# A change to a kernel

A Trainium2 kernel in raw Bass. Each change is traced through the code before it is run; then its result is given, and at the end why.

## The inputs

The reference program's inputs, by name, type and shape:

~~~text
x: float32 [128, 32, 256]
ctx_1024: float32 [128, 257, 256]
L0_xattn_Wq: float32 [256, 256]
L0_xattn_bq: float32 [256]
L0_xattn_Wk: float32 [256, 256]
L0_xattn_bk: float32 [256]
L0_xattn_Wv: float32 [256, 256]
L0_xattn_bv: float32 [256]
L0_xattn_Wo: float32 [256, 256]
L0_xattn_bo: float32 [256]
L0_attn_q_w: float32 [256, 256]
L0_attn_q_b: float32 [256]
L0_attn_k_w: float32 [256, 256]
L0_attn_k_b: float32 [256]
L0_attn_v_w: float32 [256, 256]
L0_attn_v_b: float32 [256]
L0_attn_o_w: float32 [256, 256]
L0_attn_o_b: float32 [256]
L0_attn_qn_scale: float32 [256]
L0_attn_kn_scale: float32 [256]
L0_ffn_gate_w: float32 [256, 8]
L0_ffn_gate_b: float32 [8]
L0_ffn_w1: float32 [8, 256, 1024]
L0_ffn_b1: float32 [8, 1024]
L0_ffn_w2: float32 [8, 1024, 256]
L0_ffn_b2: float32 [8, 256]
~~~

## The kernel

This version passes the check below. Parts that the changes do not touch are left out, as marked.

~~~python
from contextlib import ExitStack
import numpy as np
import concourse.bass as bass
from concourse import mybir
F32 = mybir.dt.float32
F32R = mybir.dt.float32r
BF16 = mybir.dt.bfloat16
I32 = mybir.dt.int32
ALU = mybir.AluOpType
ACT = mybir.ActivationFunctionType
AX = mybir.AxisListType
P = 128
B, L, D = 128, 32, 256
S = 257
SE = S + 1
SM = 256
H, HD = 16, 16
C = D // P
TB = P // L
T = B * L // P
HH = H // C
# ... lines 22 to 61 left out
def build(nc, a, out):
    ctx = ExitStack()
    with ctx:
# ... lines 65 to 79 left out
        b_q, b_k, b_v = (sb(n, [P, C]) for n in ("b_q", "b_k", "b_v"))
# ... lines 81 to 92 left out
        xq, xn, xnT, qT = sb("xq", [P, D]), sb("xn", [P, D]), sb("xnT", [P, C, P]), sb("qT", [P, C, P])
# ... lines 94 to 97 left out
        probT = sb("probT", [P, C, 2, HH * L])
# ... lines 99 to 105 left out
        qbd2 = sb("qbd2", [P, C, HH, P])
        v2 = sb("v2", [P, D])
        th, tabs, sneg = (sb(n, [P, 2 * D]) for n in ("th", "tabs", "sneg"))
        wbd = sb("wbd", [P, H, P])
# ... lines 110 to 119 left out
        seen = sb("seen", [P, E], BF16)
# ... lines 121 to 136 left out
        sh_c = shared[:, 0:C * P].rearrange("p (c n) -> p c n", c=C)
        spare = score[:, 1, 0:C * P]
        spare_c = spare.rearrange("p (c n) -> p c n", c=C)
        counts = gather[:, 0, 0, 0:E]
        sh_pair = shared[:, :].rearrange("p (c g n) -> p c g n", c=C, g=2)
        names = """const_in wq_in wkv_in weights_in bf_consts scaled zeroed klast_done vlast_done last_ps
            xq_in xr_in xn_stat xn_pow xn_done qt_ps xnT_done q_ps qT_done qbd_in
# ... lines 144 to 154 stand in the diff
        s = {n: sem(n) for n in names}
        ctx_in = [sem("ctx_in0"), sem("ctx_in1")]
        block = ctx.enter_context(nc.Block())
        def settle(eng):
            eng.sem_inc(s["settled"], 1)
# ... lines 160 to 170 stand in the diff
            return i <= T - 2, i <= T - 1, 1 <= i <= T, 2 <= i
        def pairs(x):
            return x[:, :].rearrange("p (h d o) -> p h d o", d=HD // 2, o=2)
        def sines(o):
# ... lines 175 to 180 stand in the diff
                sp.wait_ge(s["ctx_parts"], floor0(TB * t + 2 * r - 2))
                b = TB * t + 2 * r
                for c in range(C):
                    sp.dma_start(ctxT[:, r, c], a["ctxT"][c * P:(c + 1) * P, bass.ds(b, 2), :]).then_inc(ctx_in[r], 16)
            def load_x(dst, t, done):
                sp.dma_start(dst[:, :], a["x"][bass.ds(P * t, P), :]).then_inc(s[done], 16)
            def send_diag(src, dst, done):
                for h in range(HH):
                    sp.dma_start(dst(h), src(h)).then_inc(s[done], 16)
            def send_queries(t):
                sp.wait_ge(s["qT_done"], t + 1)
                settle(sp)
                sp.wait_ge(s["qbd_parts"], floor0(TB * t))
                settle(sp)
                send_diag(lambda h: qT[HD * h:HD * (h + 1), :, :].rearrange("p c (j q) -> p c j q", j=TB),
                          lambda h: qbd[HD * h:HD * (h + 1), :, :, h, :], "qbd_in")
            load_x(xq, 0, "xq_in")
            sp.dma_start(const[:, :], a["const"]).then_inc(s["const_in"], 16)
            sp.dma_start(wq[:], a["Wq"].rearrange("(c p) n -> p c n", c=C)).then_inc(s["wq_in"], 16)
            load_ctx(0, 0)
            sp.dma_start(b_q[:, :], a["bq"].rearrange("(c p) -> p c", c=C),
                         allow_slow_non_contiguous=True).then_inc(s["wq_in"], 16)
            load_ctx(0, 1)
            sp.wait_ge(s["zeroed"], 1)
            send_queries(0)
            def load_weights():
                for dst, src in ((qn, "qn"), (kn, "kn")):
                    sp.dma_start(dst[:, :], a[src].rearrange("(c p) -> p c", c=C),
                                 allow_slow_non_contiguous=True).then_inc(s["weights_in"], 16)
                for dst, src in ((aqk[:, :, 0:D], "q_w"), (aqk[:, :, D:2 * D], "k_w"), (av[:], "v_w"), (wo[:], "Wo"),
                                 (ao[:], "o_w"), (gw[:], "gate_w")):
                    sp.dma_start(dst, a[src].rearrange("(c p) n -> p c n", c=C)).then_inc(s["weights_in"], 16)
                for dst, src in ((r_o[:, :], "bo"), (r_v2[:, :], "v_b"), (r_o2[:, :], "o_b"),
                                 (r_qk[:, 0:D], "q_b"), (r_qk[:, D:2 * D], "k_b"), (r_g[:, :], "gate_b")):
# ... lines 215 to 223 stand in the diff
                    load_x(xr, 0, "xr_in")
                if once(i, 1):
                    sp.wait_ge(s["slots_init"], 2)
                    for n in range(E * CAP // P):
                        sp.dma_start(slots[n * P:(n + 1) * P, :], row[:, :]).then_inc(s["slots_zero"], 16)
                if s1 and xa:
                    sp.wait_ge(s["x1_done"], i)
# ... lines 231 to 236 stand in the diff
                    if once(i, 1):
                        sp.wait_ge(s["zeroed"], 3)
                    sp.wait_ge(s["qkT_done"], i)
                    send_diag(lambda h: qkT[HD * h:HD * (h + 1), 0:C, :],
                              lambda h: qbd2[HD * h:HD * (h + 1), :, h, :], "qbd2_in")
                if s2:
                    sp.wait_ge(s["x2_done"], i - 1)
                    sp.dma_start(out[bass.ds(P * (i - 2), P), :], row[:, D:2 * D]).then_inc(s["x2_out"], 16)
            tiles(loop=sp.Fori, body=body)
            sp.wait_ge(s["sent"], 16 * T)
            def load_rows(e, r):
                sp.dma_start(ra[:, r, :], slots[bass.ds(CAP * e, P), :]).then_inc(s[f"ra_in{r}"], 16)
                sp.dma_start(rb[:, r, :], slots[bass.ds(CAP * e + P, CR), :]).then_inc(s[f"ra_in{r}"], 16)
            def load_expert(e, r):
                sp.dma_start(w1[:, r], a["w1"][bass.ds(e, 1), :, :].rearrange("a (c p) f -> p (a c) f", c=C)
                             ).then_inc(s[f"w1_in{r}"], 16)
                sp.dma_start(w2[:, r], a["w2"][bass.ds(e, 1), :, :].rearrange("a (t p) d -> p (a t) d", t=FT)
# ... lines 254 to 256 left out
            with sp.Fori(0, E // 2 - 1) as i:
                for r in range(2):
                    sp.wait_ge(s["et_ps"], 2 * i + r + 1)
                    settle(sp)
                    load_expert(2 * i + r + 2, r)
                    sp.wait_ge(s[f"fin_out{r}"], 32 * i + 32)
                    load_rows(2 * i + r + 2, r)
            for r in range(2):
                sp.wait_ge(s[f"fin_out{r}"], 32 * (E // 2))
            sp.wait_ge(s["x2_out"], 16 * T)
        @block.tensor
        def _(pe):
# ... lines 269 to 277 left out
            def transpose_queries(t):
                pe.wait_ge(s["xn_done"], t + 1)
                for c in range(C):
                    last = nc.tensor.transpose(sh_c[:, c], xn[:, c * P:(c + 1) * P], k["ident"])
                last.then_inc(s["qt_ps"], 1)
            def project_queries(t):
# ... lines 284 to 287 left out
                last.then_inc(s["q_ps"], 1)
# ... lines 289 to 307 left out
            def scores(t, j):
# ... lines 309 to 312 left out
                if j == 0 and (not isinstance(t, int) or t >= 2):
                    pe.wait_ge(s["v2_done"], t - 1)
# ... lines 315 to 351 left out
            def last_probs(t):
                pe.wait_ge(s["plast_done"], TB * (t + 1))
                for c in range(C):
                    for g in range(2):
                        last = mm(sh_c[:, c], k["spread"][:, g * P:(g + 1) * P],
                                  plast[:, 2 * c + g, :, :].rearrange("p j q -> p (j q)"), start=g == 0, stop=g == 1)
                last.then_inc(s["ll_ps"], 1)
            def project_out(x, w, ready, t, done):
# ... lines 360 to 362 left out
                last.then_inc(s[done], 1)
            def transpose_rows(x, ready, t, done, to):
# ... lines 365 to 367 left out
                last.then_inc(s[done], 1)
            def project_qk(t):
                if once(t):
# ... lines 371 to 376 left out
                last.then_inc(s["qk_ps"], 1)
            def project_v2(t):
# ... lines 379 to 383 left out
                last.then_inc(s["v2_ps"], 1)
            def transpose_qk(t):
                pe.wait_ge(s["rope_done"], t + 1)
                for c in range(2 * C):
                    last = nc.tensor.transpose(shared[:, c * P:(c + 1) * P], qk[:, c * P:(c + 1) * P], k["ident"])
                last.then_inc(s["qkt_ps"], 1)
            def scores2(t):
                pe.wait_ge(s["qbd2_in"], 16 * HH * (t + 1))
                for c in range(C):
                    for j in range(TB):
                        last = mm(shared[32 * j:32 * j + 32, c * D:(c + 1) * D], qkT[:, C + c, 32 * j:32 * j + 32],
# ... lines 395 to 401 stand in the diff
                                  wbd[:, 8 * c + 2 * g:8 * c + 2 * g + 2, :].rearrange("p h n -> p (h n)"),
                                  start=True, stop=True)
                last.then_inc(s["sm_ps"], 1)
            def weighted_values2(t):
                pe.wait_ge(s["v2_done"], t + 1)
                for c in range(C):
                    for g in range(4):
                        last = mm(shared[32 * g:32 * g + 32, c * D:(c + 1) * D], v2[:, c * P + 32 * g:c * P + 32 * g + 32],
                                  wbd[:, 8 * c + 2 * g:8 * c + 2 * g + 2, :].rearrange("p h n -> p (h n)"),
# ... lines 411 to 417 left out
            def positions(t):
                pe.wait_ge(s["oh_done"], t + 1)
                pe.wait_ge(s["seen_done"], t + 1)
                pe.wait_ge(s["ext_step"], min(2 * t + 6, 2 * T) if isinstance(t, int) else 2 * t + 6)
# ... lines 422 to 428 left out
            def spare_free(xa, t, j):
                if xa:
# ... lines 431 to 433 left out
            turn("qT_done", 1)
            pe.wait_ge(s["wq_in"], 32)
# ... lines 436 to 441 left out
            def body(i):
                q, xa, s1, s2 = stages(i)
                t1, t2 = i - 1, i - 2
                if not isinstance(i, int):
                    reader[:] = "logit_done", i - 2
                t3 = (t2 - 1) if not isinstance(i, int) or i >= 3 else None
                between = {
                    (0, 0): lambda: (t3 is not None and positions(t3),
                                     s1 and (turn("att_tmp", t1 + 1), last_probs(t1))),
                    (0, 1): s2 and (lambda: (turn("relu_done", t2 + 1), scores2(t2))),
                    (0, 2): s1 and (lambda: (turn("x1_step", 3 * t1 + 1), project_out(att, wo, "att_done", t1, "o1_ps"))),
                    (0, 3): q and (lambda: (turn("xnT_done", i + 2), transpose_queries(i + 1))),
                    (1, 0): q and (lambda: (turn("qT_done", i + 2), project_queries(i + 1))),
                    (1, 1): s1 and (lambda: (spare_free(xa, i, 1), transpose_rows(y1, "y1_done", t1, "y1t_ps", spare_c))),
                    (1, 2): s2 and (lambda: (turn("sm_step", 2 * (t2 + 1)), weight_sums(t2))),
                    (1, 3): s2 and (lambda: (turn("ext2_step", 2 * (t2 + 1)), weighted_values2(t2))),
                    (2, 0): s1 and (lambda: (turn("qk_done", t1 + 1), project_qk(t1))),
                    (2, 2): s2 and (lambda: (turn("x2_step", 3 * t2 + 1), project_out(att2, ao, "att2_done", t2, "o2_ps"))),
                    (2, 3): s1 and (lambda: (turn("qkT_done", t1 + 1), transpose_qk(t1))),
                    (3, 0): s2 and (lambda: (turn("y2T_done", t2 + 1), transpose_rows(row, "y2_done", t2, "y2t_ps", sh_c))),
                    (3, 1): s2 and (lambda: (turn("logit_done", t2 + 1), gate(t2))),
                    (3, 2): s1 and (lambda: (spare_free(xa, i, 3), project_v2(t1))),
                }
                def short(j, place):
                    if between.get((j, place)):
                        between[j, place]()
                for j in range(TB):
                    ahead = xa and (j < TB - 1 or q)
                    ta, ja = (i, j + 1) if j < TB - 1 else (i + 1, 0)
                    if xa:
                        scores(i, j)
                    short(j, 0)
                    if ahead:
                        keys(ta, ja)
                    short(j, 1)
                    if ahead:
                        values(ta, ja)
                    short(j, 2)
                    if xa:
                        transpose_probs(i, j)
                    short(j, 3)
                    if xa:
                        weighted_values(i, j)
# ... lines 485 to 530 left out
        def _(act):
            af = nc.scalar.activation
# ... lines 533 to 540 left out
                    act.dma_start(w2[:, r], a["w2"][r, :, :].rearrange("(t p) d -> p t d", t=FT)).then_inc(s[f"w1_in{r}"], 16)
                act.dma_start(b1[:], a["b1"].rearrange("e (t p) -> p e t", t=FT),
                              allow_slow_non_contiguous=True).then_inc(s["ffb_in"], 16)
                act.dma_start(b2[:], a["b2"].rearrange("e (c p) -> p e c", c=C),
                              allow_slow_non_contiguous=True).then_inc(s["ffb_in"], 16)
# ... lines 546 to 551 stand in the diff
                for c in range(C):
                    act.wait_ge(s["max_done"], 2 * b + c + 1)
                    for g in range(2):
                        m = 2 * c + g
                        last = af(prob[:, m, :], score[:, m, 0:S], ACT.Exp, bias=nmx[:, m:m + 1], scale=1.0,
                                  accum_out=esum[:, m:m + 1])
                    last.then_inc(s["exp_done"], 1)
            def keys(t, j):
# ... lines 560 to 562 left out
                for c in range(C):
                    last = af(kT[:, j % 2, HI, c, 0:SM], kps[:, c, :], ACT.Identity, bias=b_k[:, c:c + 1], scale=1.0)
                last.then_inc(s["k_evac"], 1)
            def context_hi(t, j):
                b, r, g = TB * t + j, j // 2, j % 2
                act.wait_ge(ctx_in[r], 16 * C * (t + 1))
                act.wait_ge(s["v_done"], floor0(b - 1))
                af(ctx_p[:, g, HI, :, :], ctxT[:, r, :, g, 0:SM], ACT.Copy).then_inc(s["ctx_hi"], 1)
            def queries_hi(t, j):
                b = TB * t + j
                if j == 0:
                    act.wait_ge(s["qbd_in"], 16 * HH * (t + 1))
                act.wait_ge(s["s_done"], floor0(2 * (b - 1)))
                af(qbd_p[:, j % 2, HI, :, :], qbd[:, :, j, :, :].rearrange("p c h q -> p c (h q)"), ACT.Copy
                   ).then_inc(s["qbd_hi"], 1)
            def values(t, j):
# ... lines 579 to 581 left out
                af(vv[:, j % 2], vps[:, :, :], ACT.Copy).then_inc(s["v_evac"], 1)
            def probsT(t, j):
                b = TB * t + j
                act.wait_ge(s["pt_done"], 2 * b + 2)
                af(probT[:, 1, :, :].rearrange("p n x -> p (n x)"), score[:, 2, :], ACT.Copy).then_inc(s["ptb_evac"], 1)
            def squares(t):
                act.wait_ge(s["y1_done"], t + 1)
                act.wait_ge(s["rms_step"], t)
# ... lines 590 to 603 stand in the diff
                af(ex[:, :], logit[:, :], ACT.Exp, bias=nlm[:, 0:1], scale=1.0, accum_out=se[:, 0:1]).then_inc(s["ex_done"], 1)
            def weight_hi(part, full):
                af(part, full, ACT.Copy).then_inc(s["wparts_hi"], 1)
# ... lines 607 to 612 stand in the diff
            for c in range(C):
                last = af(klast[:, c, :], shared[:, c * P:(c + 1) * P], ACT.Identity, bias=b_k[:, c:c + 1], scale=1.0)
            last.then_inc(s["klast_done"], 1)
            act.wait_ge(s["klast_done"], 1)
            af(klast_p[:, HI], klast[:, :, :], ACT.Copy).then_inc(s["klast_hi"], 1)
            context_hi(0, 1)
            keys(0, 0)
            queries_hi(0, 0)
            values(0, 0)
            def body(i):
                q, xa, s1, s2 = stages(i)
                t1, t2 = i - 1, i - 2
                for j in range(TB):
                    ahead = xa and (j < TB - 1 or q)
                    ta, ja = (i, j + 1) if j < TB - 1 else (i + 1, 0)
                    if j == 0 and once(i):
                        load_experts()
                    if j == 3 and once(i):
                        act.wait_ge(s["scaled"], 2 * C)
                        weight_hi(aqk_p[:, HI, 0], aqk[:, 0, :])
                        weight_hi(aqk_p[:, HI, 1], aqk[:, 1, :])
                        weight_hi(av_p[:, HI], av[:, :, :])
                    if j == 3 and s2:
                        copy_rows(y2T[:, :, :], sh_c, "y2t_ps", t2, "y2T_done")
                    if xa:
                        exps(i, j)
                    if ahead:
                        keys(ta, ja)
                    if j == 0 and s2:
                        sigmoid_tanh(t2)
# ... lines 643 to 662 stand in the diff
                        act.wait_ge(s["qbd2_in"], 16 * HH * t1)
                        copy_rows(qkT[:, :, :].rearrange("p c n -> p (c n)"), shared[:, :], "qkt_ps", t1, "qkT_done")
            tiles(loop=act.Fori, body=body)
            hps = [score[:, m, 0:3 * CAP].rearrange("p (f n) -> p f n", f=3) for m in range(3)]
            act.wait_ge(s["ffb_in"], 32)
            def hidden(e):
                act.wait_ge(s["eo_ps"], e)
                for f in range(FT):
                    if f % 3 == 0:
                        act.wait_ge(s["h_ps"], 3 * e + f // 3 + 1)
                    af(hid[:, f, :], hps[f // 3][:, f % 3, :], ACT.Gelu_apprx_tanh,
                       bias=b1[:, bass.ds(e, 1), f:f + 1].rearrange("p a b -> p (a b)"), scale=1.0).then_inc(s["hid_done"], 1)
# ... lines 675 to 678 left out
        def _(dve):
            v = nc.vector
            v.memset(qbd[:], 0.0).then_inc(s["zeroed"], 1)
            v.memset(kT[:, :, :, :, SM:SE].bitcast(F32), 0.0).then_inc(s["zeroed"], 1)
            def setup(j):
                if j == 0:
                    v.memset(qbd2[:], 0.0).then_inc(s["zeroed"], 1)
                    v.memset(wbd[:], 0.0).then_inc(s["zeroed"], 1)
                if j == 1:
# ... lines 688 to 690 left out
                    v.tensor_copy(ones_bf[:, :], k["ones"]).then_inc(s["bf_consts"], 1)
                    dve.wait_ge(s["slots_init"], 1)
                    v.tensor_copy(row[:, 2 * D + 1:ROW], k["sentinel"]).then_inc(s["slots_init"], 1)
                if j == 2:
                    dve.wait_ge(s["weights_in"], 16 * 14)
                    for c in range(C):
                        v.tensor_scalar(aqk[:, c, 0:D], aqk[:, c, 0:D], qn[:, c:c + 1], None, ALU.mult
                                        ).then_inc(s["scaled"], 1)
                        v.tensor_scalar(aqk[:, c, D:2 * D], aqk[:, c, D:2 * D], kn[:, c:c + 1], None, ALU.mult
# ... lines 700 to 710 left out
            def norm_x(t):
                dve.wait_ge(s["xq_in"], 16 * (t + 1))
                norm_stats(xq[:, :], "q", "xn_stat", 3 * t)
                dve.wait_ge(s["xn_pow"], t)
                v.tensor_scalar(ve["q"][:, :], mv["q"][:, 1:2], 1e-5, None, ALU.add).then_inc(s["xn_stat"], 1)
            def norm_x_apply(t):
                dve.wait_ge(s["xn_pow"], t + 1)
                dve.wait_ge(s["qt_ps"], t)
                v.tensor_scalar(xn[:, :], xq[:, :], mv["q"][:, 0:1], rstd["q"][:, 0:1], ALU.subtract, ALU.mult
                                ).then_inc(s["xn_done"], 1)
# ... lines 721 to 723 left out
            def keys_lo(t, j):
                b = TB * t + j
                dve.wait_ge(s["k_evac"], b + 1)
                for c in range(C):
# ... lines 728 to 739 stand in the diff
                    dve.wait_ge(s["s_done"], 2 * b + c + 1)
                    v.tensor_reduce(nmx[:, 2 * c:2 * c + 2], score[:, 2 * c:2 * c + 2, 0:S], AX.X, ALU.max, negate=True
                                    ).then_inc(s["max_done"], 1)
            def normalise(t, j):
                b = TB * t + j
                for c in range(C):
# ... lines 746 to 748 left out
                    for g in range(2):
                        m = 2 * c + g
                        last = v.tensor_scalar(prob[:, m, :], prob[:, m, :], rsum[:, m:m + 1], None, ALU.mult)
# ... lines 752 to 756 left out
            def extract(t):
                dve.wait_ge(s["pv_done"], TB * (t + 1))
                v.tensor_scalar(att[:, :, :], gather[:, :, 0, :], k["even"], None, ALU.mult).then_inc(s["ext_step"], 1)
                dve.wait_ge(s["ext_step"], 2 * t + 1)
                v.scalar_tensor_tensor(att[:, :, :], gather[:, :, 1, :], k["odd"], att[:, :, :], ALU.mult, ALU.add
                                       ).then_inc(s["ext_step"], 1)
            def attended(t):
                dve.wait_ge(s["att_tmp"], t + 1)
                dve.wait_ge(s["ext_step"], 2 * t + 2)
                for c in range(C):
                    last = v.scalar_tensor_tensor(att[:, c, :], alast[:, c, :], b_v[:, c:c + 1], att[:, c, :],
                                                  ALU.add, ALU.add)
                last.then_inc(s["att_done"], 1)
            def last_values(t):
                dve.wait_ge(s["ll_ps"], t + 1)
                v.tensor_tensor(alast[:, :, :].rearrange("p c (j q) -> p (c j) q", j=TB),
                                shared[:, 0:C * P].rearrange("p (x q) -> p x q", q=L),
                                vlast[:, bass.ds(t, 1), :, :].rearrange("p a c j -> p (a c j)").unsqueeze(2)
                                .to_broadcast([P, C * TB, L]), ALU.mult).then_inc(s["att_tmp"], 1)
            def residual1(t):
# ... lines 777 to 779 left out
                v.tensor_tensor(x1[:, :], shared[:, 0:D], xr[:, :], ALU.add).then_inc(s["x1_step"], 1)
            def residual1_stats(t):
# ... lines 782 to 787 left out
                v.tensor_scalar(ve["1"][:, :], mv["1"][:, 1:2], 1e-5, None, ALU.add).then_inc(s["x1_done"], 1)
            def norm1(t):
                dve.wait_ge(s["x1_pow"], t + 1)
                v.tensor_scalar(y1[:, :], x1[:, :], mv["1"][:, 0:1], rstd["1"][:, 0:1], ALU.subtract, ALU.mult
                                ).then_inc(s["y1_done"], 1)
            def evac_qk(t):
                dve.wait_ge(s["qk_ps"], t + 1)
                dve.wait_ge(s["rrms_done"], t + 1)
                v.scalar_tensor_tensor(qk[:, :], shared[:, :], rrms[:, 0:1], r_qk[:, :], ALU.mult, ALU.add
                                       ).then_inc(s["qk_done"], 1)
                dve.wait_ge(s["qk_done"], t + 1)
                v.tensor_tensor(qkc[:, :].rearrange("p (h d) -> p h d", d=HD), qk[:, :].rearrange("p (h d) -> p h d", d=HD),
                                k["cos"].unsqueeze(1).to_broadcast([P, 2 * H, HD]), ALU.mult).then_inc(s["qkc_done"], 1)
                v.tensor_tensor(pairs(qks)[:, :, :, 1], pairs(qk)[:, :, :, 0], sines(1), ALU.mult).then_inc(s["qks_odd"], 1)
            def rope_add(t):
                dve.wait_ge(s["qkc_done"], t + 1)
                dve.wait_ge(s["qks_done"], t + 1)
                dve.wait_ge(s["qks_odd"], t + 1)
                v.tensor_tensor(qk[:, :], qkc[:, :], qks[:, :], ALU.add).then_inc(s["rope_done"], 1)
# ... lines 807 to 821 stand in the diff
                dve.wait_ge(s["sm_step"], 2 * t + 1)
                v.scalar_tensor_tensor(ssum[:, :, :], sh_pair[:, :, 1, :], k["odd"], ssum[:, :, :], ALU.mult, ALU.add
                                       ).then_inc(s["sm_step"], 1)
            def inverse2(t):
                dve.wait_ge(s["sm_step"], 2 * t + 2)
                v.reciprocal(ssum[:, :, :], ssum[:, :, :]).then_inc(s["ssum_done"], 1)
            def extract2(t):
                dve.wait_ge(s["pv2_ps"], t + 1)
                v.tensor_scalar(att2[:, :, :], sh_pair[:, :, 0, :], k["even"], None, ALU.mult).then_inc(s["ext2_step"], 1)
                dve.wait_ge(s["ext2_step"], 2 * t + 1)
                v.scalar_tensor_tensor(att2[:, :, :], sh_pair[:, :, 1, :], k["odd"], att2[:, :, :], ALU.mult, ALU.add
# ... lines 833 to 835 left out
                v.tensor_tensor(att2[:, :, :], att2[:, :, :], ssum[:, :, :], ALU.mult).then_inc(s["att2_done"], 1)
            def residual2(t):
                dve.wait_ge(s["o2_ps"], t + 1)
                if once(t):
# ... lines 840 to 842 left out
                v.tensor_tensor(row[:, D:2 * D], shared[:, 0:D], x1b[:, :], ALU.add).then_inc(s["x2_step"], 1)
            def residual2_stats(t):
# ... lines 845 to 850 left out
                v.tensor_scalar(ve["2"][:, :], mv["2"][:, 1:2], 1e-5, None, ALU.add).then_inc(s["x2_done"], 1)
            def norm2(t):
                dve.wait_ge(s["x2_pow"], t + 1)
                v.tensor_scalar(row[:, 0:D], row[:, D:2 * D], mv["2"][:, 0:1], rstd["2"][:, 0:1], ALU.subtract, ALU.mult
                                ).then_inc(s["y2_done"], 1)
            def logits(t):
                dve.wait_ge(s["g_ps"], t + 1)
                v.tensor_tensor(logit[:, :], shared[:, 0:E], r_g[:, :], ALU.add).then_inc(s["route_step"], 1)
                dve.wait_ge(s["route_step"], 5 * t + 1)
                v.tensor_reduce(nlm[:, :], logit[:, :], AX.X, ALU.max, negate=True).then_inc(s["logit_done"], 1)
            def choose(t):
# ... lines 862 to 864 left out
                v.tensor_scalar(pr[:, :], ex[:, :], rse[:, 0:1], None, ALU.mult).then_inc(s["route_step"], 1)
# ... lines 866 to 868 left out
                v.scalar_tensor_tensor(eqr[:, :], pr[:, :], row[:, 2 * D:2 * D + 1], k["rank"], ALU.is_equal, ALU.mult
# ... lines 870 to 875 left out
            def position(t):
                dve.wait_ge(s["cum_ps"], t + 1)
                dve.wait_ge(s["oh_done"], t + 1)
                v.tensor_tensor(cumoh[:, :], counts, oh[:, :], ALU.mult).then_inc(s["cum_read"], 1)
                v.tensor_tensor(seen[:, :], seen[:, :], oh[:, :], ALU.add).then_inc(s["seen_done"], 1)
                dve.wait_ge(s["cum_read"], t + 1)
                v.tensor_reduce(pos[:, :], cumoh[:, :], AX.X, ALU.add).then_inc(s["pos_done"], 1)
# ... lines 883 to 890 stand in the diff
                          shared[:, C * P:2 * C * P].rearrange("p (c t j) -> p c t j", c=C, j=TB)).then_inc(s["vlast_done"], 1)
            dve.wait_ge(s["wkv_in"], 16 * 5)
            keys_lo(0, 0)
            def body(i):
                q, xa, s1, s2 = stages(i)
                t1, t2 = i - 1, i - 2
                for j in range(TB):
                    if j == 0 and s1:
                        extract(t1)
                    if xa:
# ... lines 901 to 908 stand in the diff
                        norm1(t1)
                    if j == 2 and s1:
                        evac_qk(t1)
                    if xa:
                        normalise(i, j)
                    if j == 0:
                        if s1:
# ... lines 916 to 947 stand in the diff
                    if j == 2 and s2:
                        residual2_stats(t2)
                        norm2(t2)
                    if once(i):
                        setup(j)
            tiles(loop=dve.Fori, body=body)
            position(T - 1)
            dps = shared[:, 0:C * CAP]
            ops_ = score[:, 3, 0:C * CAP].rearrange("p (c n) -> p c n", c=C)
            def expert(i, r):
# ... lines 958 to 961 left out
                for c in range(C):
                    last = v.tensor_scalar(eo[:, c, :], ops_[:, c, :], b2_of(e, c), None, ALU.add)
# ... lines 964 to 966 left out
                v.scalar_tensor_tensor(fa[:, r, :], kps[:, 0, :], ra[:, r, 2 * D:2 * D + 1], ra[:, r, D:2 * D],
                                       ALU.mult, ALU.add)
                v.scalar_tensor_tensor(fb[:, r, :], vps[0:CR, 0, :], rb[:, r, 2 * D:2 * D + 1], rb[:, r, D:2 * D],
                                       ALU.mult, ALU.add).then_inc(s["fin_done"], 1)
# ... lines 971 to 979 left out
        def _(pool):
            g = nc.gpsimd
            def power(n, ready, count, t, done):
                pool.wait_ge(s[ready], count)
                g.tensor_tensor(rstd[n][:, :], ve[n][:, :], k["mhalf"], ALU.pow).then_inc(s[done], 1)
# ... lines 985 to 998 left out
            def rows_parts(t):
                pool.wait_ge(s["y1T_done"], t + 1)
                pool.wait_ge(s["v2_ps"], t)
# ... lines 1002 to 1006 left out
            def last_prob(t, j):
# ... lines 1008 to 1011 left out
                g.tensor_tensor(plast[:, :, j, :], k["diag"].unsqueeze(1).to_broadcast([P, MT, L]),
                                prob[:, :, SM:S].to_broadcast([P, MT, L]), ALU.mult).then_inc(s["plast_done"], 1)
            def residual_bias(t):
                pool.wait_ge(s["xr_in"], 16 * (t + 1))
                g.tensor_tensor(xr[:, :], xr[:, :], r_o[:, :], ALU.add).then_inc(s["xrb_done"], 1)
            def rms(t):
                pool.wait_ge(s["sq_done"], t + 1)
                settle(pool)
                g.tensor_scalar(mse[:, :], msq[:, :], 1e-8, None, ALU.add).then_inc(s["rms_step"], 1)
                pool.wait_ge(s["rms_step"], t + 1)
                g.tensor_tensor(rrms[:, :], mse[:, :], k["mhalf"], ALU.pow).then_inc(s["rrms_done"], 1)
            def rope_sin(t):
                pool.wait_ge(s["qk_done"], t + 1)
                g.tensor_tensor(pairs(qks)[:, :, :, 0], pairs(qk)[:, :, :, 1], sines(0), ALU.mult).then_inc(s["qks_done"], 1)
            def residual_bias2(t):
                pool.wait_ge(s["y1_done"], t + 1)
                pool.wait_ge(s["x2_step"], floor0(3 * (t - 1) + 1))
                g.tensor_tensor(x1b[:, :], x1[:, :], r_o2[:, :], ALU.add).then_inc(s["x1b_done"], 1)
            def slot_numbers(t):
                pool.wait_ge(s["top_done"], t + 1)
                settle(pool)
                g.tensor_scalar(first[:, :], top[:, :], -float(CAP), float(E * CAP - 1), ALU.mult, ALU.add
                                ).then_inc(s["slot_step"], 1)
                g.tensor_scalar(token[:, :], away[:, :], -float(E * CAP), None, ALU.add).then_inc(s["slot_step"], 1)
# ... lines 1036 to 1039 left out
                g.tensor_tensor(slot[:, :], first[:, :], pos[:, :], ALU.add).then_inc(s["slot_step"], 1)
# ... lines 1041 to 1044 left out
                g.tensor_scalar(kept[:, :], pos[:, :], float(CAP), off[:, 0:1], ALU.is_le, ALU.mult).then_inc(s["slot_step"], 1)
                pool.wait_ge(s["slot_step"], 7 * t + 6)
                g.tensor_tensor(slotf[:, :], kept[:, :], away[:, :], ALU.add).then_inc(s["slot_step"], 1)
# ... lines 1048 to 1051 left out
                g.tensor_scalar(away[:, :], away[:, :], float(P), None, ALU.add).then_inc(s["away_done"], 1)
                pool.wait_ge(s["slot_done"], t + 1)
                pool.wait_ge(s["away_done"], t + 2)
            def send(t):
                if once(t):
# ... lines 1057 to 1063 left out
            power("q", "xn_stat", 3, 0, "xn_pow")
# ... lines 1065 to 1069 left out
            pool.wait_ge(s["zeroed"], 2)
            pool.wait_ge(s["klast_parts"], 1)
            last_key(0, 0)
            queries_lo(0, 0)
            def body(i):
                q, xa, s1, s2 = stages(i)
                t1, t2 = i - 1, i - 2
# ... lines 1077 to 1084 stand in the diff
                        rope_sin(t1)
                    if xa and j < TB - 1:
                        queries_lo(i, j + 1)
                    if xa:
                        last_prob(i, j)
                    if xa and q and j == TB - 1:
                        queries_lo(i + 1, 0)
                    if xa and (j < 2 or q):
# ... lines 1093 to 1103 stand in the diff
                        slot_numbers(t2)
                        send(t2)
            tiles(loop=pool.Fori, body=body)
            with pool.Fori(0, E // 2) as i:
# ... lines 1108 to 1115 left out
def kernel(x, ctx_1024, L0_xattn_Wq, L0_xattn_bq, L0_xattn_Wk, L0_xattn_bk, L0_xattn_Wv, L0_xattn_bv, L0_xattn_Wo,
# ... lines 1117 to 1122 left out
    arrays = {
        "x": np.asarray(x).reshape(B * L, D), "ctxT": ctxT, "lastT": ctxT[:, :, S - 1], "const": constants(),
        "Wq": np.asarray(L0_xattn_Wq).T, "Wk": np.asarray(L0_xattn_Wk).T, "Wv": np.asarray(L0_xattn_Wv).T,
        "Wo": np.asarray(L0_xattn_Wo).T, "q_w": np.asarray(L0_attn_q_w).T, "k_w": np.asarray(L0_attn_k_w).T,
        "v_w": np.asarray(L0_attn_v_w).T, "o_w": np.asarray(L0_attn_o_w).T,
# ... lines 1128 to 1140 left out
~~~

## The check

Each version is built for the chip and then run in the instruction-level simulator with its race detector on. The run must end, and the outputs must be finite and agree with the reference within bounds. A version can fail by a data race, a semaphore race, a deadlock, NaN or inf, wrong values, a read of memory that it has not written, or a refusal by the build. The simulator fills memory that was never written with NaN and refuses most reads of bytes that still belong to an earlier tile.

## Change 1, to the kernel above

~~~diff
--- before.py
+++ after.py
@@ -144,11 +144,11 @@
             k_done k_evac klast_cp v_done v_evac s_done max_done exp_done rsum_done norm_done plast_done
             pt_done pta_evac ptb_evac pv_done ll_ps ext_step att_done
             xrb_done o1_ps x1_step x1_done x1_pow y1_done sq_done rms_step rrms_done x1b_done y1t_ps y1T_done
-            qk_ps qk_done qkc_done qks_done qks_odd rope_done v2_ps v2_done qkt_ps qkT_done qbd2_in s2_ps sig_done
+            qk_ps qk_done qkc_done qks_done qks_odd rope_done v2_ps v2_done qkt_ps qkT_done qbd2_in s2_ps sig01_done sig23_done
             sm_ps sm_step ssum_done pv2_ps ext2_step att2_done o2_ps x2_step x2_done x2_pow y2_done x2_out
             y2t_ps y2T_done g_ps route_step logit_done ex_done oh_done cum_ps pos_step cum_read seen_done pos_done
             slot_step slot_done sent slots_init slots_zero away_done top_done att_tmp
-            th_done relu_done sneg_exp
+            th_done relu_done tabs_done tabs_one sneg_exp
             ra_in0 ra_in1 w1_in0 w1_in1 ffb_in dt_ps dt_evac h_ps hid_done eo_ps eo_done et_ps fin_done fin_out0 fin_out1
             wparts_hi wparts_done klast_hi klast_parts ctx_hi ctx_parts qbd_hi qbd_parts k_lo y1T_hi y1T_parts
             settled""".split()
@@ -160,11 +160,10 @@
         def tiles(*, loop, body):
             for i in range(3):
                 body(i)
-            with loop(3, T - 1) as i:
+            with loop(3, T - 2) as i:
                 body(i)
-            body(T - 1)
-            body(T)
-            body(T + 1)
+            for i in range(T - 2, T + 2):
+                body(i)
         def stages(i):
             if not isinstance(i, int):
                 return True, True, True, True
@@ -175,6 +174,17 @@
             return k["sin"].rearrange("p (d o) -> p d o", o=2)[:, :, o].unsqueeze(1).to_broadcast([P, 2 * H, HD // 2])
         def once(t, n=0):
             return isinstance(t, int) and t == n
+        def norms_ahead(i):
+            return not isinstance(i, int) or i <= T - 3
+        def sigmoid_blocks(eng, t, batches, done):
+            if once(t):
+                eng.wait_ge(s["zeroed"], 4)
+            eng.wait_ge(s["sneg_exp"], t + 1)
+            eng.wait_ge(s["tabs_one"], t + 1)
+            for j in batches:
+                b = slice(32 * j, 32 * j + 32)
+                eng.tensor_tensor(wbd[b, :, b], tabs[b, :].rearrange("p (h q) -> p h q", h=H),
+                                  sneg[b, :].rearrange("p (h q) -> p h q", h=H), ALU.mult).then_inc(s[done], 1)
         @block.sync
         def _(sp):
             def load_ctx(t, r):
@@ -215,9 +225,10 @@
                     sp.dma_start(dst, a[src].partition_broadcast(P)).then_inc(s["weights_in"], 16)
             def body(i):
                 q, xa, s1, s2 = stages(i)
+                if once(i):
+                    sp.wait_ge(s["xn_done"], 1)
+                    load_x(xq, 1, "xq_in")
                 if q:
-                    sp.wait_ge(s["xn_done"], i + 1)
-                    load_x(xq, i + 1, "xq_in")
                     load_ctx(i + 1, 0)
                 if once(i):
                     load_weights()
@@ -231,6 +242,9 @@
                     load_x(xr, i, "xr_in")
                 if q:
                     load_ctx(i + 1, 1)
+                if norms_ahead(i):
+                    sp.wait_ge(s["xn_done"], i + 2)
+                    load_x(xq, i + 2, "xq_in")
                 if q:
                     send_queries(i + 1)
                 if s1:
@@ -395,7 +409,8 @@
                                   qbd2[:, c, :, 32 * j:32 * j + 32], start=True, stop=True)
                 last.then_inc(s["s2_ps"], 1)
             def weight_sums(t):
-                pe.wait_ge(s["sig_done"], TB * (t + 1))
+                pe.wait_ge(s["sig01_done"], 2 * (t + 1))
+                pe.wait_ge(s["sig23_done"], 2 * (t + 1))
                 for c in range(C):
                     for g in range(4):
                         last = mm(shared[32 * g:32 * g + 32, c * D:(c + 1) * D], k["ones"][:, 0:32],
@@ -546,6 +561,12 @@
             def copy_rows(dst, src, ready, t, done):
                 act.wait_ge(s[ready], t + 1)
                 af(dst, src, ACT.Copy).then_inc(s[done], 1)
+            def queries(t):
+                act.wait_ge(s["q_ps"], t + 1)
+                act.wait_ge(s["qbd_in"], 16 * HH * t)
+                for c in range(C):
+                    last = af(qT[:, c, :], sh_c[:, c], ACT.Identity, bias=b_q[:, c:c + 1], scale=1.0)
+                last.then_inc(s["qT_done"], 1)
             def exps(t, j):
                 b = TB * t + j
                 act.wait_ge(s["plast_done"], b)
@@ -590,14 +611,17 @@
                 af(sq[:, :], y1[:, :], ACT.Square, scale=float(1 / np.sqrt(D)), accum_out=msq[:, 0:1]).then_inc(s["sq_done"], 1)
             def sigmoid_tanh(t):
                 act.wait_ge(s["s2_ps"], t + 1)
-                act.wait_ge(s["sig_done"], TB * t)
+                act.wait_ge(s["sig01_done"], 2 * t)
+                act.wait_ge(s["sig23_done"], 2 * t)
                 af(th[:, :], shared[:, :], ACT.Tanh, scale=float(SCALE / 2)).then_inc(s["th_done"], 1)
                 af(sneg[:, :], shared[:, :], ACT.Relu, scale=-1.0).then_inc(s["relu_done"], 1)
             def sigmoid_exp(t):
                 act.wait_ge(s["th_done"], t + 1)
                 act.wait_ge(s["relu_done"], t + 1)
-                af(tabs[:, :], th[:, :], ACT.Abs)
+                af(tabs[:, :], th[:, :], ACT.Abs).then_inc(s["tabs_done"], 1)
                 af(sneg[:, :], sneg[:, :], ACT.Exp, scale=float(-SCALE)).then_inc(s["sneg_exp"], 1)
+                act.wait_ge(s["tabs_done"], t + 1)
+                af(tabs[:, :], tabs[:, :], ACT.Identity, bias=k["ones"][:, 0:1], scale=1.0).then_inc(s["tabs_one"], 1)
             def gate_exp(t):
                 act.wait_ge(s["logit_done"], t + 1)
                 act.wait_ge(s["route_step"], floor0(5 * t))
@@ -607,6 +631,8 @@
             act.wait_ge(s["wkv_in"], 16 * 5)
             weight_hi(wk_p[:, HI], wk[:, :, :])
             copy_rows(xnT[:, :, :], sh_c, "qt_ps", 0, "xnT_done")
+            act.wait_ge(s["wq_in"], 32)
+            queries(0)
             weight_hi(wv_p[:, HI], wv[:, :, :])
             context_hi(0, 0)
             act.wait_ge(s["last_ps"], 1)
@@ -643,20 +669,21 @@
                     if j == 1 and s1:
                         squares(t1)
                         copy_rows(y1T[:, :, :], spare_c, "y1t_ps", t1, "y1T_done")
-                    if ahead and j < 3:
-                        queries_hi(ta, ja)
+                    if j == 1 and q:
+                        queries(i + 1)
                     if j == 3 and s2:
                         gate_exp(t2)
                     if ahead:
+                        queries_hi(ta, ja)
                         values(ta, ja)
-                    if ahead and j == 3:
-                        queries_hi(ta, ja)
-                    if xa and (j < 2 or q):
+                    if xa and j < 3 and (j < 2 or q):
                         context_hi(*((i, j + 2) if j < 2 else (i + 1, j - 2)))
                     if j == 0 and s2:
                         sigmoid_exp(t2)
                     if xa:
                         probsT(i, j)
+                    if xa and j == 3 and q:
+                        context_hi(i + 1, 1)
                     if j == 0 and q:
                         copy_rows(xnT[:, :, :], sh_c, "qt_ps", i + 1, "xnT_done")
                     if j == 2 and s1:
@@ -728,12 +755,6 @@
                     last = v.scalar_tensor_tensor(kT[:, j % 2, LO, c, 0:SM], kps[:, c, :], b_k[:, c:c + 1],
                                                   kT[:, j % 2, HI, c, 0:SM].bitcast(F32), ALU.add, ALU.subtract)
                 last.then_inc(s["k_lo"], 1)
-            def queries(t):
-                dve.wait_ge(s["q_ps"], t + 1)
-                dve.wait_ge(s["qbd_in"], 16 * HH * t)
-                for c in range(C):
-                    last = v.tensor_scalar(qT[:, c, :], sh_c[:, c], b_q[:, c:c + 1], None, ALU.add)
-                last.then_inc(s["qT_done"], 1)
             def maxima(t, j):
                 b = TB * t + j
                 for c in range(C):
@@ -807,15 +828,6 @@
             def evac_v2(t):
                 dve.wait_ge(s["v2_ps"], t + 1)
                 v.tensor_tensor(v2[:, :], spare, r_v2[:, :], ALU.add).then_inc(s["v2_done"], 1)
-            def sigmoid_blocks(t, batches):
-                if once(t):
-                    dve.wait_ge(s["zeroed"], 4)
-                dve.wait_ge(s["sneg_exp"], t + 1)
-                for j in batches:
-                    b = slice(32 * j, 32 * j + 32)
-                    v.scalar_tensor_tensor(wbd[b, :, b], tabs[b, :].rearrange("p (h q) -> p h q", h=H), 1.0,
-                                           sneg[b, :].rearrange("p (h q) -> p h q", h=H), ALU.add, ALU.mult
-                                           ).then_inc(s["sig_done"], 1)
             def sums2(t):
                 dve.wait_ge(s["sm_ps"], t + 1)
                 v.tensor_scalar(ssum[:, :, :], sh_pair[:, :, 0, :], k["even"], 2e-8, ALU.mult, ALU.add).then_inc(s["sm_step"], 1)
@@ -883,8 +895,6 @@
             norm_x(0)
             norm_x_apply(0)
             weight_lo(wk_p[:, LO], wk[:, :, :], wk_p[:, HI], 1)
-            dve.wait_ge(s["wq_in"], 32)
-            queries(0)
             weight_lo(wv_p[:, LO], wv[:, :, :], wv_p[:, HI], 2)
             dve.wait_ge(s["klast_done"], 1)
             v.tensor_copy(vlast[:, :, :, :].rearrange("p t c j -> p c t j"),
@@ -901,8 +911,8 @@
                         maxima(i, j)
                     if j == 0 and (not isinstance(i, int) or i >= 3):
                         position(t2 - 1)
-                    if j == 0 and q:
-                        norm_x(i + 1)
+                    if j == 0 and once(i):
+                        norm_x(1)
                     if j == 0 and s1:
                         last_values(t1)
                     if j == 1 and s1:
@@ -916,32 +926,32 @@
                             attended(t1)
                         if q:
                             norm_x_apply(i + 1)
-                    if j == 1 and s2:
-                        sigmoid_blocks(t2, (2, 3))
-                    if j == 1 and q:
-                        queries(i + 1)
                     if j == 3 and s2:
                         logits(t2)
-                    if xa and (j < TB - 1 or q):
+                    if xa and (j < TB - 1 or q) and j != 2:
                         keys_lo(*((i, j + 1) if j < TB - 1 else (i + 1, 0)))
                     if j == 0 and s1:
                         residual1(t1)
                     if j == 1 and s2:
                         sums2(t2)
+                    if j == 2 and s1:
+                        rope_add(t1)
                     if j == 2 and s2:
                         residual2(t2)
-                    if j == 2 and s1:
-                        rope_add(t1)
                     if xa:
                         probsT(i, j)
+                    if xa and j == 2:
+                        keys_lo(i, 3)
                     if j == 3 and s1:
                         evac_v2(t1)
                     if j == 3 and s2:
                         choose(t2)
+                    if j == 3 and norms_ahead(i):
+                        norm_x(i + 2)
                     if j == 0 and s1:
                         residual1_stats(t1)
                     if j == 0 and s2:
-                        sigmoid_blocks(t2, (0, 1))
+                        sigmoid_blocks(dve, t2, (0, 1), "sig01_done")
                     if j == 1 and s2:
                         inverse2(t2)
                         extract2(t2)
@@ -1077,8 +1087,8 @@
                 for j in range(TB):
                     if xa and (j < TB - 1 or q):
                         last_key(*((i, j + 1) if j < TB - 1 else (i + 1, 0)))
-                    if j == 0 and q:
-                        power("q", "xn_stat", 3 * (i + 2), i + 1, "xn_pow")
+                    if j == 0 and once(i):
+                        power("q", "xn_stat", 6, 1, "xn_pow")
                     if j == 0 and s1:
                         residual_bias(t1)
                     if j == 2 and s1:
@@ -1093,11 +1103,18 @@
                         context_lo(*((i, j + 2) if j < 2 else (i + 1, j - 2)))
                     if j == 0 and s1:
                         power("1", "x1_done", t1 + 1, t1, "x1_pow")
+                    if j == 0 and s2:
+                        if s1:
+                            pool.wait_ge(s["x1_pow"], t1 + 1)
+                        sigmoid_blocks(pool, t2, (2, 3), "sig23_done")
+                        pool.wait_ge(s["sig23_done"], 2 * (t2 + 1))
                     if j == 1 and s1:
                         rms(t1)
                         rows_parts(t1)
                     if j == 2 and s2:
                         power("2", "x2_done", t2 + 1, t2, "x2_pow")
+                    if j == 3 and norms_ahead(i):
+                        power("q", "xn_stat", 3 * (i + 3), i + 2, "xn_pow")
                     if j == 3 and s1:
                         residual_bias2(t1)
                     if j == 3 and s2:
~~~

### Trace

1. Hunks in order.
- Names: `sig_done` becomes `sig01_done` and `sig23_done`; `tabs_done` and `tabs_one` are new.
- `tiles`: the loop covers 3..T-3 (T = 32, so 3..29), then static bodies 30..33.
- New `norms_ahead`; `sigmoid_blocks` now takes an engine and touches wbd, tabs, sneg.
- SP: xq tile 1 loads at body 0, and tile i+2 later in each body.
- PE: `weight_sums` waits both new semaphores.
- ACT: gains `queries` (shared PSUM, b_q, qT) and the +1 on tabs; `queries_hi` at j=3 and `context_hi(i+1,1)` move.
- DVE: loses `queries`; `norm_x(i+2)` goes to j=3; `keys_lo(i,3)` follows `probsT(i,2)`; `rope_add` precedes `residual2`.
- Pool: `power("q")` goes to j=3; sigmoid blocks 2, 3 arrive at j=0.

2. Tile bounds. Is every norm made once? Preamble gives tile 0, body 0 at j=0 gives tile 1, and bodies 0..T-3 at j=3 give 2..T-1 = 31. `norm_x_apply(i+1)` runs for i <= T-2 = 30, so tiles 1..31. In the symbolic loop `norms_ahead` is always true and its last i is 29, loading tile 31. Body 30 is static and loads none. The counts agree.

3. xq reuse. SP runs `sp.wait_ge(s["xn_done"], i + 2)` before `load_x(xq, i + 2, "xq_in")`. xn_done reaches i+2 with `norm_x_apply(i+1)`, the last printed reader of xq tile i+1. At i=0: wait 1, load tile 1; wait 2, load tile 2. At i=10: wait 12, load 12. Only one load of xq is in flight, so xq_in multiples of 16 are unambiguous. This closes.

4. mv, ve and rstd "q". `norm_x(i+2)` starts with `xq_in >= 16*(i+3)`, which lies behind xn_done i+2, so the apply that read mv and rstd has finished. It overwrites ve after `dve.wait_ge(s["xn_pow"], t)` with t = i+2, so powers 0..i+1 have read it. Pool waits `3 * (i + 3)`, three per tile through tile i+2. At body 0 the literal 6 is two tiles, for t=1. The apply waits `xn_pow >= i+2`, met by the power of tile i+1 in body i-1. Inside `norm_stats` some lines are left out; whether a scratch is shared between norms is not shown.

5. Can the new SP order hang? In body i SP needs, up to its send of the queries, ctx_parts 4i+2, x1_done i (DVE j=0), ctx_parts 4i+4 (`context_lo(i,3)`, Pool j=1), xn_done i+2 (DVE j=0), qT_done i+2 (ACT j=1) and qbd_parts 4i+4 (`queries_lo(i,3)`, Pool j=2). DVE blocks on the new xq only at j=3, Pool on its statistics only at j=3. None of SP's earlier waits needs those. `slot_numbers(t2)` reads pos, which `position` produces in DVE's next body; Pool's power comes before `slot_numbers`, and DVE's `norm_x` before the next body. No cycle.

6. `queries` on ACT. It reads sh_c after q_ps t+1 and writes qT after `qbd_in >= 128*t`, so every DMA reading old qT has landed. b_q is covered by `act.wait_ge(s["wq_in"], 32)`, both increments of 16. PE marks this use with `turn("qT_done", i + 2)`, so the next writer of the bank follows ACT's read, whichever engine reads. The `turn` body is left out, but the count and name are unchanged.

7. Does `queries(i+1)` hold up what feeds it? At j=1 ACT first does `y1T`, needing PE place (1,1); q_ps comes from (1,0), earlier on PE. PE's (1,2) turn then waits qT_done, while ACT needs nothing from (1,2) before `queries`. In setup, `queries(0)` precedes `weight_hi(wv...)`. PE shows `turn("qT_done", 1)` and the wq wait; the following lines are left out. In the previous order DVE took `queries(0)` before `weight_lo(wv...)`, so that projection did not hang on wv's low part, and no printed line makes it need the high one.

8. `queries_hi(i+1,0)` before `values` at j=3. It needs qbd_in 128*(i+2), from SP's send. That send needs ACT j=1 and Pool j=2, both past. s_done 2*(4i+3) is scores through (i,2). The delayed v_evac is not required by any of those. `context_hi(i+1,1)` after `probsT(i,3)`: b = 4i+5 asks v_done 4i+4, and pt_done for (i,3) needs no later context on the printed lines. Pool's `context_lo` waits for it, but `last_prob(i,3)` is ahead of that on Pool.

9. tabs. Abs increments tabs_done; ACT waits t+1, then adds `k["ones"][:, 0:1]` in place and increments tabs_one. The bias form out = func(scale·in + bias) with a [P,1] pointer is what the Trainium skill gives for ACTIVATE. Are the constants loaded for ACT? PE's transpose with `k["ident"]` from the same const load precedes qt_ps, which ACT waited on. The product (|th|+1)·sneg equals the old fused expression.

10. wbd blocks. The first use is t=0 in body 2: both engines wait zeroed 4, behind the wbd memset. Both wait sneg_exp and tabs_one t+1. Write against old readers: sneg_exp follows s2_ps, whose matmul PE issues after the previous `weighted_values2`, and MATMULs complete in order by the Trainium skill. PE then waits 2*(t+1) on each semaphore: for t=0, 2 and 2. ACT's next tanh waits 2*t on each before sneg is overwritten, and tabs after it. Pool operands are SBUF, no PSUM; partitions 64..95 and 96..127 match in all three operands.

11. Pool place at j=0. `x1_pow` t1+1 was just requested; at i=33 s1 is false and it is skipped. sneg_exp needs `s2_ps` from PE (0,1), whose inputs need from Pool only earlier work. `weight_sums` at (1,2) and DVE `sums2` come later. The end wait 2*(t2+1) settles Pool's own pair. Closed.

12. DVE moves. At j=2 `keys_lo(i,3)` follows `probsT(i,2)`, needing pt_done of (i,2). PE order is scores, keys(i,3), values(i,3), transpose_probs(i,2), and only then scores(i,3), the consumer of k_lo. The kps bank stays held until k_lo, and batches stay ordered 4i+2, 4i+3, 4i+4. `rope_add` needs `qks_done` from Pool's `rope_sin`, which needs qk_done issued earlier by DVE; `residual2` behind it still gets o2_ps. No cycle.

13. The static body 30. On the printed lines PE's `reader` is set only for symbolic i; the value it carries past the loop was needed before at body 31 and is now at body 30, one tile earlier in both count and loop end. The omitted `turn` decides, and no printed dependency changes.

14. Weighing: no fault followed. The riskiest new access is Pool writing wbd[64:128] beside DVE, closed by `eng.wait_ge(s["tabs_one"], t + 1)` and the two waits in `weight_sums`. Residual risk lies in omitted PE setup lines and `norm_stats`. The forecast is a pass.

Verdict before the run: it passes the check (chance of passing: 80 in 100).

### Result

The version failed with a data race.

~~~text
RaceCondition: Serialization hazard (Pool instruction with Q7 core 4 reading SBUF partitions 64-79 then Pool instruction with Q7 core 0 reading SBUF partitions 64-79): the earlier instruction completes at semaphore $190 >= 16 and engine Pool has only waited for $190 >= 0 when the current instruction issues; two Q7 cores both reading, or both writing, the same 16 SBUF partitions at the same time can corrupt data and hang the Pool engine (seen on trn2 hardware). Make the Pool engine wait for the earlier instruction's completion before it issues the current one.
Earlier instruction:
I-5428 :  PL DMACopy out=[dt.float32@slots_set:[[514, 1280], [1, 514]]] in=[dt.float32@row_set:[[514, 128], [1, 514]], dt.int32@sloti_set:[[1, 128], [1, 1]], R[Pool_val_1279_5426]] queue=qPoolDynamic mode=Copy oob_is_err=False cce_op=AluOpType.bypass single_packet=False ant_dge_precooked=False  update:S[sent]+=16
Current instruction:
I-5470 :  PL TensorTensor wait:S[tabs_one]>=R[Pool_tmp_5466] out=[dt.float32@wbd_set+131136:[[2048, 32], [128, 16], [1, 32]]] in=[dt.float32@tabs_set+32768:[[512, 32], [1, 512]], dt.float32@sneg_set+32768:[[512, 32], [1, 512]]] op=AluOpType.mult  update:S[sig23_done]++1
~~~

## Trying a fix

The message pairs the DMACopy that `send` issues, I-5428, reading `row` (514 columns) over 128 partitions, with the TensorTensor I-5470 that writes wbd and increments `sig23_done`. The DMA completes at `sent` >= 16, semaphore $190; Pool has waited only for 0. Pool compute counts its Q7 cores from the operand's start partition, so the block starting at partition 64 gives partitions 64-79 to core 0, while the DMA gives them to core 4. The change set this off by calling `sigmoid_blocks(pool, t2, (2, 3), "sig23_done")`. Body 2 sends tile 0 at j=3; body 3 reaches these blocks with t2 = 1. The `x1_pow` wait covers Pool compute, not the asynchronous DMA. Before the blocks, Pool needs all t2 earlier sends, 16 each: `16 * t2`. Waiting there holds up no earlier Pool work and also covers body 33, where the `x1_pow` wait is skipped.

~~~diff
--- before.py
+++ after.py
@@ -1107,4 +1107,5 @@
                         if s1:
                             pool.wait_ge(s["x1_pow"], t1 + 1)
+                        pool.wait_ge(s["sent"], 16 * t2)
                         sigmoid_blocks(pool, t2, (2, 3), "sig23_done")
                         pool.wait_ge(s["sig23_done"], 2 * (t2 + 1))
~~~

At t2 = 0 the wait is for 0; at t2 = 1 it is for 16, and at t2 = 31 for 496, always the sends already issued. SP's final wait of `16 * T` confirms 16 per tile. Those DMAs need nothing later from Pool, so no cycle follows. The next increment of `sent` comes after this wait on Pool. The remaining risk is a second fault, hidden so far, in the moved steps of later bodies or in left-out lines. Chance of passing: 84 in 100.

The patched version passed the check.

The run confirms that one wait, `pool.wait_ge(s["sent"], 16 * t2)`, is enough for the check; the patched version was not run on a chip. It cures the fault and takes back no part of the change. It gives up the overlap of the preceding send with the blocks and the Pool work behind them. That the `x1_pow` wait covers Pool's compute was not tested alone. No other printed place needs the same wait.

## Why change 1 failed

The rule comes from the message: two Q7 cores must not both read, or both write, the same 16 partitions at the same time, and Pool must have waited for the earlier instruction's completion, even when that instruction is a DMA. In the kernel before the change `send` stood too, but DVE ran the blocks, so no printed Pool compute started at partition 64.

The hazard is real on trn2. Whether this pair would strike is unclear: the Trainium skill calls Pool per-Q7 strict FIFO, so waiting for the later `x1_pow` suggests core 4 had left the DMA, while the checker accepts only `sent`. In body 33 the `x1_pow` wait is skipped, so that argument does not reach the send of tile 30 there; the added wait does.

The trace in hindsight. Step 10 stopped short at a sentence that is true in itself: "Pool operands are SBUF, no PSUM; partitions 64..95 and 96..127 match in all three operands." It compared operands within one instruction and never asked which Q7 core serves partition 64 when the operand starts there, or which other core served it in earlier Pool work. Step 11 closed the place with "The end wait 2*(t2+1) settles Pool's own pair", having tested chiefly for deadlock. It did not ask why the change surrounds these two blocks with waits on Pool's own increments; those waits mark a same-engine hazard. The printed body shows `send(t2)` at j = 3 ahead of the next body's blocks, and the only printed wait on `sent` was SP's `sp.wait_ge(s["sent"], 16 * T)`; the patched version adds one on Pool. Step 14 picked the right instruction but the wrong partner: it weighed Pool's write of wbd beside DVE, and closed the point with ACT's `tabs_one` and PE's waits, neither of which tells Pool that its own DMA finished.

To carry over. When compute on a partition slice moves to Pool, recount the Q7 cores from the slice's start and check that Pool has waited for the completion of each earlier Pool instruction, DMAs included, in which a different core touches those partitions.
